# A change to a kernel

A Trainium2 kernel in raw Bass. Each change is traced through the code before it is run; then its result is given, and at the end why.

## The inputs

From the reference program:

~~~python
kernel_name = 'mk_gnn_resnorm_d2_gnn_r64_35e775'
_drawn_inputs = setup_inputs
def setup_inputs(seed: int=0):
    np.random.seed(seed)
    _w = jnp.asarray
    def _rec_inputs():
        import jax
        import jax.numpy as jnp
        _gk = jax.random.key(seed)
        x = -0.0002117 + 1 * jax.random.normal(jax.random.fold_in(_gk, 1), (100000, 256), jnp.float32)
        src = jax.random.randint(jax.random.fold_in(_gk, 2), (25000,), 0, 100000, jnp.int32)
        dst = jax.random.randint(jax.random.fold_in(_gk, 3), (25000,), 0, 100000, jnp.int32)
        _o = jnp.argsort(dst, stable=True)
        src = src[_o]
        dst = dst[_o]
        return (x, src, dst)
    x, src, dst = _rec_inputs()
    def _L0_gnn_setup():
        import jax, jax.numpy as jnp
        import numpy as np
        N_NODES = 100000
        N_EDGES = 25000
        D_IN = 256
        D_OUT = 256
        key = jax.random.key(seed)
        k1, k2, k3, k4 = jax.random.split(key, 4)
        x = jax.random.normal(k1, (N_NODES, D_IN), dtype=jnp.float32)
        edge_index = jax.random.randint(k2, (2, N_EDGES), 0, N_NODES, dtype=jnp.int64)
        W = jax.random.normal(k3, (D_OUT, D_IN), dtype=jnp.float32) * (1.0 / np.sqrt(D_IN))
        b = jax.random.normal(k4, (D_OUT,), dtype=jnp.float32) * 0.01
        return {'x': x, 'edge_index': edge_index, 'W': W, 'b': b}
    _L0_gnn_all = _L0_gnn_setup()
    _L0_gnn_in = {k: v for k, v in _L0_gnn_all.items() if k in ('W', 'b')}
    del _L0_gnn_all
    def _L1_gnn_setup():
        import jax, jax.numpy as jnp
        import numpy as np
        N = 100000
        E = 50000
        FIN = 256
        FOUT = 256
        K = 4
        key = jax.random.key(seed)
        k1, k2, k3 = jax.random.split(key, 3)
        x = jax.random.normal(k1, (N, FIN), dtype=jnp.float32)
        edge_index = jax.random.randint(k2, (2, E), 0, N, dtype=jnp.int32)
        stdv = 1.0 / np.sqrt(FIN * K)
        weights = jax.random.uniform(k3, (K, FIN, FOUT), dtype=jnp.float32, minval=-stdv, maxval=stdv)
        return {'x': x, 'edge_index': edge_index, 'weights': weights}
    _L1_gnn_all = _L1_gnn_setup()
    _L1_gnn_in = {k: v for k, v in _L1_gnn_all.items() if k in ('weights',)}
    del _L1_gnn_all
    return {'x': x, 'src': src, 'dst': dst, 'L0_gnn_W': _L0_gnn_in['W'], 'L0_gnn_b': _L0_gnn_in['b'], 'L1_gnn_weights': _L1_gnn_in['weights']}
def setup_inputs(seed=0):
    import zlib
    import numpy as np
    out = dict(_drawn_inputs(seed))
    spreads = {}
    factors = {'L0_gnn_b': 8.0}
    for name, (base, spread) in spreads.items():
        noise = np.random.default_rng([zlib.crc32(name.encode()), seed]).standard_normal(out[name].shape)
        drawn = base * np.exp(spread * noise) if base else spread * noise
        out[name] = jnp.asarray(drawn.astype(out[name].dtype))
    for name, factor in factors.items():
        out[name] = (out[name] * factor).astype(out[name].dtype)
    return out
~~~

## The kernel

This version passes the check below. Parts that the changes do not touch are left out, as marked.

~~~python
from contextlib import ExitStack
import concourse.bass as bass
from concourse import mybir
ALU = mybir.AluOpType
ACT = mybir.ActivationFunctionType
F32 = mybir.dt.float32
I32 = mybir.dt.int32
P = 128
EPS = 1e-5
def gnn_kernel(nc, x, src, dst, w0, b0, w1, out):
    N, D = x.shape
    E = src.shape[0]
    K = w1.shape[0]
    C = D // P
    G = 8
    NT = -(-(2 * E) // (P * G)) * G
    NB = NT // G
    A = 4
    PT = NT // A
# ... lines 20 to 28 left out
    DR = 4 * P
    ND = -(-N // DR)
    DU = 2
    assert D == 256 and K == 4 and EP * EF == E and NT % (A * 1) == 0 and PT <= P
    assert 2 * E <= NT * P <= NSORT and N < PAD and ND == 2 * NB * DU and 2 * EF <= FREE
    with ExitStack() as ctx:
        def sb(name, shape, dt=F32):
            return ctx.enter_context(nc.sbuf_tensor(name, shape, dt))
        def psum(name):
            return ctx.enter_context(nc.psum_tensor(name, [P, 512], F32))
        def sem(name):
            return ctx.enter_context(nc.semaphore(name))
# ... lines 41 to 50 left out
        eps = sb("eps", [P, 1])
# ... lines 52 to 93 left out
        got = sb("got", [P, G, D])
        own = sb("own", [P, G, D])
        key_bc = sb("key_bc", [P, G, P])
        eq = sb("eq", [P, G, P])
        agg = sb("agg", [P, G, D])
        x1 = sb("x1", [P, G, D])
        x1t = sb("x1t", [P, G, D])
        res = sb("res", [P, G, D])
# ... lines 102 to 104 left out
        firsts_t = sb("firsts_t", [P, C, NT])
        lasts_t = sb("lasts_t", [P, C, NT])
        seam_last = sb("seam_last", [P, A, D])
        seam_first = sb("seam_first", [P, A, D])
        seam_cnt = sb("seam_cnt", [P, 2, A])
        seam_cn = sb("seam_cn", [P, A])
        seam_agg = sb("seam_agg", [P, C, A, PT])
        seam_own = sb("seam_own", [P, A, D])
        seam_x1 = sb("seam_x1", [P, A, D])
        seam_x1t = sb("seam_x1t", [P, A, C, PT])
        seam_res = sb("seam_res", [P, A, D])
        dx = sb("dx", [P, DU, 4, D])
        dx1 = sb("dx1", [P, DU, 4, D])
        dx1t = sb("dx1t", [P, DU, 4, D])
        dy = sb("dy", [P, DU, 4, D])
# ... lines 120 to 125 stand in the diff
        const_set = sem("const_set")
        guard_set = sem("guard_set")
        signs_set = sem("signs_set")
# ... lines 129 to 172 left out
        r_copied = sem("r_copied")
        var_done = sem("var_done")
        std_done = sem("std_done")
# ... lines 176 to 186 stand in the diff
        dmul = sem("dmul")
        dadded = sem("dadded")
        dy_done = sem("dy_done")
# ... lines 190 to 207 left out
        class Steps:
            def __init__(self, eng, s, base=0):
                self.eng, self.s, self.base, self.n = eng, s, base, 0
            def did(self, ins):
                ins.then_inc(self.s, 1)
                self.n += 1
            def settle(self):
                self.eng.wait_ge(self.s, self.base + self.n)
        def col(t, a, j):
            return t[:, bass.ds(a + j, 1)]
# ... lines 218 to 230 left out
                    yield "flip", k
        STEP_V, FLIP_V = 7, 1
        moves = sum(kind != "flip" for kind, _ in network())
# ... lines 234 to 246 stand in the diff
            for h, (node, part) in enumerate(((src, dst), (dst, src))):
                for c, v in enumerate((node, part)):
                    sp.dma_start(edge_i[0:EP, c, h * EF:(h + 1) * EF],
# ... lines 250 to 269 left out
            def keys(gb, i):
                if not (isinstance(gb, int) and gb == 0):
                    sp.wait_ge(eq_done, G * gb)
                sp.dma_start(key_bc[:, :, :],
                             keys_dram[bass.ds(P + i * (G * P), G * P)].partition_broadcast(P)
                             ).then_inc(key_in, 16)
            def pair_rows(t, i, q):
                return t[bass.ds(i * (G * P) + 2 * q * P, 2 * P), :].rearrange("(t s) d -> s t d", s=P)
            def pair_x1t(i, q):
                return x1t_dram[bass.ds(i, 1), :, 2 * q * D:(2 * q + 2) * D].rearrange("a p f -> (a p) f")
# ... lines 280 to 282 left out
            def load_x1t(s, i, q):
                gb = s * NB + i
                if isinstance(gb, int) and gb == NB:
# ... lines 286 to 289 left out
            def store_rows(s, i, q):
                sp.wait_ge(r_copied, HP * (s * NB + i) + q + 1)
                sp.dma_start(pair_rows(rows_dram[3 - s], i, q), res[:, 2 * q:2 * q + 2, :]).then_inc(r_out[q], 16)
            def store_edges(i):
                sp.wait_ge(r_copied, HP * (3 * NB + i + 1))
# ... lines 295 to 337 stand in the diff
                load_x1t(1, 0, q)
            def later_stage(s, i, last=False):
                if not last:
                    keys(s * NB + i + 1, i + 1)
                elif s < 3:
                    keys((s + 1) * NB, 0)
                for q in range(HP):
                    if not last:
                        load_x1t(s, i + 1, q)
                    elif s < 3:
                        load_x1t(s + 1, 0, q)
                    if s < 3:
                        store_rows(s, i, q)
                if s == 3:
                    store_edges(i)
            for s in (1, 2, 3):
                with sp.Fori(0, NB - 1) as i:
                    later_stage(s, i)
                later_stage(s, NB - 1, last=True)
# ... lines 357 to 368 left out
            sp.wait_ge(dy_out[0], 32 * NB)
            sp.wait_ge(dy_out[1], 32 * NB)
# ... lines 371 to 374 left out
        def _(gp):
            gp.memset(ident[:, :], 0.0).then_inc(const_set, 1)
            gp.memset(ones[:, :], 1.0).then_inc(const_set, 1)
            gp.memset(eps[:, :], EPS).then_inc(const_set, 1)
# ... lines 379 to 390 left out
            def take(i, b, fields, nth):
                lo, hi = fields
                gp.tensor_copy(index_now[:, b, :, 0:hi - lo], index[:, bass.ds(G * i, G), lo:hi]).then_inc(idx_ready, 1)
# ... lines 394 to 431 left out
            def keep_starts(i, b):
                gp.wait_ge(start_in[b], (i - b) * (8 * G) + 16 * G)
                gp.tensor_copy(index[:, bass.ds(G * i, G), 5], start_now[:, b, :]).then_inc(starts_kept, 1)
            def first_stage(i, b, fresh, first):
                if not fresh:
                    keep_starts(i - 2, b)
                    gp.wait_ge(got_used, G * (i - 1))
                    gp.wait_ge(x1_done, HP * (i - 1))
                    gp.wait_ge(starts_kept, i - 1)
                take(i, b, (2, 5), i + (NB + 1))
                for j in range(G):
                    if not first:
                        gp.wait_ge(got_used, G * (i - 1) + j + 1)
                        gp.sem_inc(passed_g, 1)
                    gather(got[:, j, :], x[:, :], b, j, 0, "x", got_in[j])
                    if not first:
                        gp.wait_ge(x1_done, HP * (i - 1) + j // 2 + 1)
                        gp.sem_inc(passed_g, 1)
                    gather(own[:, j, :], x[:, :], b, j, 1, "x", own_in[j])
                    gather(start_now[:, b, j:j + 1], start_dram[:, :], b, j, 2, "place", start_in[b])
# ... lines 452 to 461 left out
            def later_stage(s, i, b, wait_half, last=False, do_gather=True, do_scatter=False):
# ... lines 463 to 482 left out
            for s in (1, 2, 3):
                if s == 3:
                    for u in range(DU):
                        gp.wait_ge(dy_out[u], 32 * NB)
# ... lines 487 to 497 left out
        def _(pe):
            pe.wait_ge(const_set, 4)
            pe.wait_ge(weights_in, 48)
            for c in range(C):
                for o in range(C):
                    mm = pe.transpose(bank[0][:, (c * C + o) * P:(c * C + o + 1) * P],
                                      w0_in[:, o, c * P:(c + 1) * P], ident[:, :])
            mm.then_inc(w0_turned, 1)
            pe.wait_ge(signs_set, 1)
            for n in range(LOGN - LOGF):
                mm = pe.transpose(bank[1 + n // 4][:, (n % 4) * P:(n % 4 + 1) * P], sign_row[:, n, :], ident[:, :])
            mm.then_inc(signs_turned, 1)
# ... lines 510 to 512 left out
            for kind, _ in network():
                if kind == "turn":
                    pe.wait_ge(sort_v, nv)
                    for h in range(3):
                        for a in range(A):
                            mm = pe.transpose(bank[h][:, a * P:(a + 1) * P], buf[:, h, a * P:(a + 1) * P], ident[:, :])
                    mm.then_inc(sort_turned, 1)
# ... lines 520 to 527 left out
            for n, t in enumerate((sort_out[:, 0, :], flag_x, whole_x, partner_x, dest_x, sort_out[:, 1, :], own_id_x, start_x)):
                for a in range(A):
                    mm = pe.transpose(bank[n][:, a * P:(a + 1) * P], t[:, a * P:(a + 1) * P], ident[:, :])
# ... lines 531 to 556 stand in the diff
                for q in range(HP):
                    if not first:
                        pe.wait_ge(r_copied, HP * (i - 1) + q + 1)
                    for j in (2 * q, 2 * q + 1):
                        pe.wait_ge(eq_done, G * i + j + 1)
                        pe.wait_ge(got_in[j], 16 * i + 16)
                        for c in range(C):
# ... lines 564 to 577 stand in the diff
                        for c in range(C):
# ... lines 579 to 585 stand in the diff
                    for j in (2 * q, 2 * q + 1):
                        for c in range(C):
                            mm = pe.transpose(bank[q][:, ((j % 2) * C + c) * P:((j % 2) * C + c + 1) * P],
                                              x1[:, j, c * P:(c + 1) * P], ident[:, :])
                    mm.then_inc(turned, 1)
                for q in range(HP):
                    pe.wait_ge(x1t_copied, HP * i + q + 1)
                    for j in (2 * q, 2 * q + 1):
                        for c in range(C):
# ... lines 595 to 611 stand in the diff
                pe.wait_ge(x1t_in[q], 16 * (gb - NB) + 16)
                for j in (2 * q, 2 * q + 1):
                    o = bank[q][:, (j % 2) * D:(j % 2 + 1) * D]
                    for c in range(C):
                        pe.matmul(o, own[:, j, c * P:(c + 1) * P], wk[:, 3 - s, c, :], start=(c == 0), stop=False)
                    if s == 3:
                        for c in range(C):
                            pe.matmul(bank[q][:, (j % 2) * D + c * P:(j % 2) * D + (c + 1) * P],
# ... lines 620 to 623 left out
                    mm = pe.matmul(o, eq[:, j, :], got[:, j, :], start=False, stop=True)
                    mm.then_inc(got_used, 1)
            def seam_first_stage():
# ... lines 627 to 629 left out
                pe.wait_ge(dadded, 4 * 2 * NB)
                pe.wait_ge(seam_mask, A)
                for c in range(C):
                    for a in range(A):
                        pe.transpose(bank[c][0:PT, a * P:(a + 1) * P], lasts_t[:, c, a:NT:A], ident[:, :])
                for a in range(A):
                    mm = pe.transpose(bank[5][0:PT, a * P:(a + 1) * P], count[:, a:NT:A], ident[:, :])
                mm.then_inc(sm_rows, 1)
                pe.wait_ge(sm_rows_c, 4)
                for c in range(C):
# ... lines 640 to 643 left out
                for b in range(A):
                    for a in range(A):
                        mm = pe.matmul(bank[4][0:PT, b:b + 1], seam_eq[0:PT, a, b, :],
                                       seam_cnt[0:PT, 1, a:a + 1], start=(a == 0), stop=(a == A - 1))
                mm.then_inc(sm_sum, 1)
                pe.wait_ge(sm_agg, C + 1)
                for a in range(A):
                    for c in range(C):
                        mm = pe.matmul(bank[a // 2][0:PT, (a % 2) * D:(a % 2 + 1) * D], seam_agg[:, c, a, :],
                                       w0t[:, c, :], start=(c == 0), stop=(c == C - 1))
                mm.then_inc(sm_h, 1)
                pe.wait_ge(sm_x1, 1)
                for a in range(A):
                    for c in range(C):
                        mm = pe.transpose(bank[2 + a // 2][:, ((a % 2) * C + c) * PT:((a % 2) * C + c + 1) * PT],
                                          seam_x1[0:PT, a, c * P:(c + 1) * P], ident[0:PT, 0:PT])
                mm.then_inc(sm_turned, 1)
                pe.wait_ge(sm_x1t, 2)
                for a in range(A):
                    for c in range(C):
                        mm = pe.matmul(bank[a // 2][0:PT, (a % 2) * D:(a % 2 + 1) * D], seam_x1t[:, a, c, :],
                                       wk[:, 3, c, :], start=(c == 0), stop=(c == C - 1))
                mm.then_inc(sm_r, 1)
            def seam(s):
                pe.wait_ge(r_copied, HP * NB * (s + 1))
                pe.wait_ge(sm_in, 32 * s)
                for a in range(A):
# ... lines 671 to 673 left out
                    for b in range(A):
                        mm = pe.matmul(o, seam_eq[0:PT, b, a, :], seam_last[0:PT, b, :], start=False, stop=(b == A - 1))
                mm.then_inc(sm_r, 1)
            dense_only(0, True)
            with pe.Fori(1, NB) as i:
                dense_only(i)
            first_stage(0, True)
            with pe.Fori(1, NB) as i:
                first_stage(i, False)
            seam_first_stage()
            for s in (1, 2, 3):
                pe.wait_ge(sm_res, s)
                with pe.Fori(0, NB) as i:
# ... lines 687 to 690 left out
        def _(act):
            HP = G // 2
            act.wait_ge(w0_turned, 1)
            act.copy(w0t[:, :, :].rearrange("p c d -> p (c d)"), bank[0][:, :]).then_inc(w0_copied, 1)
            act.wait_ge(signs_turned, 1)
            act.copy(signs[:, 0:4], bank[1][:, 0:4 * P:P]).then_inc(signs_copied, 1)
            act.copy(signs[:, 4:LOGN - LOGF], bank[2][:, 0:(LOGN - LOGF - 4) * P:P]).then_inc(signs_copied, 1)
            nv, nturn, ncopy, buf, other = SORT_V0, 0, 0, sort_a, sort_b
            for kind, _ in network():
                if kind == "turn":
                    nturn += 1
                    act.wait_ge(sort_turned, nturn)
                    for h in range(3):
                        act.copy(other[:, h, :], bank[h][:, :]).then_inc(sort_copied, 1)
                    ncopy += 3
                elif kind == "step":
                    act.wait_ge(sort_v, nv)
                    act.wait_ge(sort_copied, ncopy)
                    act.copy(other[:, 1:3, :], buf[:, 1:3, :]).then_inc(sort_copied, 1)
                    ncopy += 1
                nv += {"step": STEP_V, "flip": FLIP_V, "turn": 0}[kind]
                if kind != "flip":
# ... lines 713 to 719 stand in the diff
                        act.wait_ge(h_done, HP * (i - 1) + q + 1)
                    copy_pair(agg, q, agg_copied)
                    v = bank[q][:, :].rearrange("p (g c f) -> p c g f", g=2, c=C)
                    act.copy(firsts_t[:, :, bass.ds(G * i + 2 * q, 2)], v[:, :, :, 0]).then_inc(agg_copied, 1)
                    act.copy(lasts_t[:, :, bass.ds(G * i + 2 * q, 2)], v[:, :, :, P - 1]).then_inc(agg_copied, 1)
# ... lines 725 to 735 stand in the diff
                    act.wait_ge(turned, HP * i + q + 1)
# ... lines 737 to 750 stand in the diff
                if s < 3 or (isinstance(i, int) and i == 0):
                    act.wait_ge(r_out[q], 16 * gb)
                else:
                    act.wait_ge(y_done, HP * (i - 1) + q + 1)
                    act.wait_ge(edge_out, 32 * i)
                copy_pair(res, q, r_copied)
# ... lines 757 to 765 stand in the diff
                act.copy(dx1t[:, u, 2 * v:2 * v + 2, :].rearrange("p g d -> p (g d)"), bank[(5, 6, 7, 5)[n]][:, :]).then_inc(dx1t_copied, 1)
            def seam_first_stage():
                act.wait_ge(sm_rows, 1)
                for c in range(C):
                    act.copy(seam_last[0:PT, :, c * P:(c + 1) * P],
                             bank[c][0:PT, :].rearrange("p (a f) -> p a f", a=A)).then_inc(sm_rows_c, 1)
                v = bank[5][0:PT, :].rearrange("p (a f) -> p a f", a=A)
                act.copy(seam_cnt[0:PT, 0, :], v[:, :, 0]).then_inc(sm_rows_c, 1)
                act.copy(seam_cnt[0:PT, 1, :], v[:, :, P - 1]).then_inc(sm_rows_c, 1)
                seam_root(0)
                act.wait_ge(sm_turned, 1)
                for h in range(2):
                    act.copy(seam_x1t[:, 2 * h:2 * h + 2, :, :].rearrange("p a c f -> p (a c f)"),
                             bank[2 + h][:, 0:2 * C * PT]).then_inc(sm_x1t, 1)
                act.wait_ge(sm_r, 1)
                act.copy(seam_res[0:PT, 0:2, :].rearrange("p a d -> p (a d)"), bank[0][0:PT, :])
                act.copy(seam_res[0:PT, 2:4, :].rearrange("p a d -> p (a d)"), bank[1][0:PT, :]).then_inc(sm_res, 1)
# ... lines 783 to 800 stand in the diff
                    rows(s, i, q)
                    if s == 3 and q > 0:
# ... lines 803 to 805 left out
            for s in (1, 2, 3):
                later_stage(s, 0)
                with act.Fori(1, NB) as i:
# ... lines 809 to 811 left out
        def _(ve):
# ... lines 813 to 817 left out
            for n in range(LOGN - LOGF):
                v = sign_row[:, n, :].rearrange("p (b h j) -> p b h j", h=2, j=1 << n)
                ins = ve.memset(v[:, :, 1, :], -1.0)
            ins.then_inc(signs_set, 1)
# ... lines 822 to 829 left out
            sv = Steps(ve, sort_v)
            sv.did(ve.tensor_copy(sort_a[0:EP, 0, 0:2 * EF], edge_i[0:EP, 0, 0:2 * EF]))
            sv.did(ve.tensor_scalar(sort_a[0:EP, 2, 0:EF], edge_i[0:EP, 1, 0:EF], FLAG, None, ALU.add))
            sv.did(ve.tensor_copy(sort_a[0:EP, 2, EF:2 * EF], edge_i[0:EP, 1, EF:2 * EF]))
            ve.wait_ge(place_set, 1)
            sv.did(ve.tensor_scalar(sort_a[0:EP, 1, 0:EF], place_i[0:EP, 0:EF], float(EF), None, ALU.add))
# ... lines 836 to 886 left out
            ve.tensor_scalar(carry_a[:, :], zeros[:, 0:P], begin_x[:, FREE - 1:FREE], None, ALU.add).then_inc(carry_v, 1)
            ve.wait_ge(carry_turned, 1)
            ve.tensor_tensor_scan(carry_b[:, 1:P + 1], zeros[:, 0:P], bank[0][:, 0:P], 0.0, ALU.add, ALU.max).then_inc(carry_v, 1)
# ... lines 890 to 907 left out
            fv.did(ve.tensor_scalar(seam_d[:, :], kf, SKIP, None, ALU.add))
            fv.settle()
            fv.did(ve.scalar_tensor_tensor(seam_dest[:, 1, :], seam_a[:, :], -SKIP, seam_d[:, :], ALU.mult, ALU.add))
            fv.settle()
            fv.did(ve.tensor_scalar(seam_d[:, :], start_x[:, 0:FREE:P], SKIP, None, ALU.add))
            fv.settle()
            fv.did(ve.scalar_tensor_tensor(seam_dest[:, 0, :], seam_a[:, :], -SKIP, seam_d[:, :], ALU.mult, ALU.add))
            fv.did(ve.tensor_copy(seam_node[:, :], kf))
            ve.wait_ge(first_back, 16)
            for a in range(A):
                ins = ve.tensor_scalar(seam_eq[0:PT, a, :, :], first_bc[0:PT, :, :], key[0:PT, a * P + P - 1:a * P + P], None, ALU.is_equal)
            ins.then_inc(seam_facts, 1)
# ... lines 920 to 931 left out
            def equal(gb, i, flagged, js=range(G)):
                for j in js:
                    if j == js[0]:
                        ve.wait_ge(key_in, 16 * gb + 16)
                    if not (isinstance(gb, int) and gb == 0):
                        ve.wait_ge(got_used, G * (gb - 1) + j + 1)
                    if flagged:
                        ve.tensor_scalar(eq[:, j, :], key_bc[:, j, :], kcol[:, bass.ds(G * i + j, 1)],
                                         flagcol[:, bass.ds(G * i + j, 1)], ALU.is_equal, ALU.mult).then_inc(eq_done, 1)
                    else:
                        ve.tensor_scalar(eq[:, j, :], key_bc[:, j, :], kcol[:, bass.ds(G * i + j, 1)],
# ... lines 943 to 994 stand in the diff
                ve.wait_ge(cnt_copied, i + 1)
                for j in range(G):
# ... lines 997 to 1003 stand in the diff
                    if not first:
                        ve.wait_ge(turned, HP * (i - 1) + q + 1)
                    pair = slice(2 * q, 2 * q + 2)
                    st.did(ve.tensor_tensor(x1[:, pair, :].rearrange("p g d -> p (g d)"),
                                            own[:, pair, :].rearrange("p g d -> p (g d)"), bank[q][:, :], ALU.add))
                    st.settle()
                    for j in (2 * q, 2 * q + 1):
                        st.did(ve.bn_stats(stat[:, j, :], x1[:, j, :]))
                    st.settle()
                    plain_wait()
                    for j in (2 * q, 2 * q + 1):
                        ins = ve.bn_aggr(mv[:, j, :], stat[:, j, :])
                    ins.then_inc(var_done, 1)
                def norm(q):
                    ve.wait_ge(std_done, HP * i + q + 1)
                    pair = slice(2 * q, 2 * q + 2)
                    st.did(ve.reciprocal(rstd[:, pair], rstd[:, pair]))
                    st.settle()
                    st.did(ve.tensor_tensor(rstd[:, pair], rstd[:, pair], wholecol[:, bass.ds(G * i + 2 * q, 2)], ALU.mult))
                    st.settle()
                    for j in (2 * q, 2 * q + 1):
                        ins = ve.tensor_scalar(x1[:, j, :], x1[:, j, :], mv[:, j, 0:1], rstd[:, j:j + 1], ALU.subtract, ALU.mult)
                        if j % 2 == 0:
                            st.did(ins)
                    ins.then_inc(x1_done, 1)
                stats(0)
                for q in range(1, HP):
                    stats(q)
# ... lines 1032 to 1042 stand in the diff
            assert st.n == LN0, st.n
            with ve.Fori(1, NB - 1) as i:
                first_stage(i)
            first_stage(NB - 1, last=True)
            sm = Steps(ve, sm_v)
            def seam_norm(t_out, n):
                sm.settle()
                for a in range(A):
                    sm.did(ve.bn_stats(seam_stat[0:PT, a, :], t_out[0:PT, a, :]))
                sm.settle()
                for a in range(A):
                    ins = ve.bn_aggr(seam_mv[0:PT, a, :], seam_stat[0:PT, a, :])
                ins.then_inc(sm_var, 1)
                ve.wait_ge(sm_std, n + 1)
                sm.did(ve.reciprocal(seam_rstd[0:PT, :], seam_rstd[0:PT, :]))
                sm.settle()
                for a in range(A):
                    ins = ve.tensor_scalar(t_out[0:PT, a, :], t_out[0:PT, a, :], seam_mv[0:PT, a, 0:1],
                                           seam_rstd[0:PT, a:a + 1], ALU.subtract, ALU.mult)
                return ins
            ve.wait_ge(sm_sum, 1)
            for c in range(C):
                ve.tensor_tensor(seam_agg[:, c, :, :], bank[2 + c][:, 0:A * PT].rearrange("p (a q) -> p a q", a=A),
                                 firsts_t[:, c, :].rearrange("p (q a) -> p a q", a=A), ALU.add).then_inc(sm_agg, 1)
            ve.tensor_tensor(seam_cn[0:PT, :], bank[4][0:PT, 0:A], seam_cnt[0:PT, 0, :], ALU.add).then_inc(sm_agg, 1)
            ve.wait_ge(sm_agg, C + 1)
            ve.wait_ge(sm_own, 16 * A)
            for a in range(A):
                sm.did(ve.scalar_tensor_tensor(seam_own[0:PT, a, :], bias_bc[0:PT, :], seam_cn[0:PT, a:a + 1],
                                               seam_own[0:PT, a, :], ALU.mult, ALU.add))
            sm.settle()
            ve.wait_ge(sm_h, 1)
            for h in range(2):
                sm.did(ve.tensor_tensor(seam_x1[0:PT, 2 * h:2 * h + 2, :].rearrange("p a d -> p (a d)"),
                                        seam_own[0:PT, 2 * h:2 * h + 2, :].rearrange("p a d -> p (a d)"), bank[h][0:PT, :], ALU.add))
            seam_norm(seam_x1, 0).then_inc(sm_x1, 1)
            def seam(s):
# ... lines 1080 to 1082 left out
                for h in range(2):
                    ins = ve.tensor_tensor(seam_res[0:PT, 2 * h:2 * h + 2, :].rearrange("p a d -> p (a d)"),
# ... lines 1085 to 1087 left out
                if s == 3:
# ... lines 1089 to 1092 left out
                    ins = seam_norm(seam_res, 1)
                ins.then_inc(sm_res, 1)
# ... lines 1095 to 1100 left out
            def last_stage(i, last=False):
                st = Steps(ve, ln3_v, LN3 * i)
                def stats(q):
# ... lines 1104 to 1108 left out
                    for j in (2 * q, 2 * q + 1):
                        ins = ve.bn_aggr(mv[:, j, :], stat[:, j, :])
                    ins.then_inc(var_done, 1)
                def norm(q):
# ... lines 1113 to 1116 left out
                    for j in (2 * q, 2 * q + 1):
                        if not (isinstance(i, int) and i == 0):
                            ve.wait_ge(scattered[j], 16 * i)
                        ins = ve.tensor_scalar(x1[:, j, :], res[:, j, :], mv[:, j, 0:1], rstd[:, j:j + 1], ALU.subtract, ALU.mult)
                    ins.then_inc(y_done, 1)
# ... lines 1122 to 1156 left out
~~~

## The check

Each version is built for the chip and then run in the instruction-level simulator with its race detector on. The run must end, and the outputs must be finite and agree with the reference within bounds. A version can fail by a data race, a semaphore race, a deadlock, NaN or inf, wrong values, a read of memory that it has not written, or a refusal by the build. The simulator fills memory that was never written with NaN and refuses most reads of bytes that still belong to an earlier tile.

## Change 1, to the kernel above

~~~diff
--- before.py
+++ after.py
@@ -120,6 +120,7 @@
         dstat = sb("dstat", [P, DU, 2, 4, 6])
         dmv = sb("dmv", [P, DU, 2, 4, 2])
         drstd = sb("drstd", [P, DU, 2, 4])
+        dshift = sb("dshift", [P, DU, 2, 4])
         bank = [psum(f"bank{n}") for n in range(8)]
         edges_in = sem("edges_in")
         weights_in = sem("weights_in")
@@ -176,11 +177,12 @@
         y_done = sem("y_done")
         ln0_v = sem("ln0_v")
         ln3_v = sem("ln3_v")
-        dense_v = sem("dense_v")
+        dense_v = [[sem(f"dense_v{h}{u}") for u in range(DU)] for h in range(2)]
         dx_in = [sem(f"dx_in{u}") for u in range(DU)]
         dy_out = [sem(f"dy_out{u}") for u in range(DU)]
-        dvar = sem("dvar")
-        dstd = sem("dstd")
+        dvar = [sem(f"dvar{h}") for h in range(2)]
+        dstd = [sem(f"dstd{h}") for h in range(2)]
+        dscale = [sem(f"dscale{h}") for h in range(2)]
         dx1_done = sem("dx1_done")
         dturned = sem("dturned")
         dx1t_copied = sem("dx1t_copied")
@@ -234,13 +236,13 @@
         sort_out = (sort_a, sort_b)[moves % 2]
         SORT_V = sum({"step": STEP_V, "flip": FLIP_V, "turn": 0}[kind] for kind, _ in network()) + 5
         SORT_V0 = 5
-        def dense_base(s, i, u):
-            g = (s * NB + i) * DU + u
+        def dense_base(m, u):
+            g = m * DU + u
             if isinstance(g, int):
                 return max(N - (ND - g) * DR, 0)
             return g * DR + (N - ND * DR)
-        def dense_rows(t, s, i, u):
-            return t[bass.ds(dense_base(s, i, u), DR), :].rearrange("(p g) d -> p (g d)", g=4)
+        def dense_rows(t, m, u):
+            return t[bass.ds(dense_base(m, u), DR), :].rearrange("(p g) d -> p (g d)", g=4)
         @block.sync
         def _(sp):
             HP = G // 2
@@ -295,43 +297,49 @@
                 for h, p in enumerate((0, P - 1)):
                     sp.dma_start(edge_dram[bass.ds(G * i, G), h, :].rearrange("(a g) d -> a g d", a=1),
                                  res[p:p + 1, :, :]).then_inc(edge_out, 16)
-            def load_dense(r, i):
-                m = r * NB + i
+            def load_dense(m, u):
+                if not (isinstance(m, int) and m == 0):
+                    sp.wait_ge(dx1_done, DU * (m - 1) + u + 1)
+                sp.dma_start(dx[:, u, :, :].rearrange("p g d -> p (g d)"), dense_rows(x, m, u)).then_inc(dx_in[u], 16)
+            def store_dense(m, u):
+                sp.wait_ge(dy_done, DU * m + u + 1)
+                if isinstance(m, int) and m == 0 and u == 1:
+                    sp.wait_ge(dy_out[0], 16)
+                sp.dma_start(dense_rows(out, m, u), dy[:, u, :, :].rearrange("p g d -> p (g d)")
+                             ).then_inc(dy_out[u], 16)
+            for m in range(2):
                 for u in range(DU):
-                    if not (isinstance(m, int) and m == 0):
-                        sp.wait_ge(dx1_done, DU * (m - 1) + u + 1)
-                    sp.dma_start(dx[:, u, :, :].rearrange("p g d -> p (g d)"), dense_rows(x, r, i, u)).then_inc(dx_in[u], 16)
-            def store_dense(r, i):
-                m = r * NB + i
+                    load_dense(m, u)
+            for u in range(DU):
+                store_dense(0, u)
+                load_dense(2, u)
+            with sp.Fori(1, NB - 1) as i:
                 for u in range(DU):
-                    sp.wait_ge(dy_done, DU * m + u + 1)
-                    if isinstance(m, int) and m == 0 and u == 1:
-                        sp.wait_ge(dy_out[0], 16)
-                    sp.dma_start(dense_rows(out, r, i, u), dy[:, u, :, :].rearrange("p g d -> p (g d)")
-                                 ).then_inc(dy_out[u], 16)
-            load_dense(0, 0)
-            load_dense(0, 1)
-            store_dense(0, 0)
-            with sp.Fori(1, NB - 1) as i:
-                load_dense(0, i + 1)
-                store_dense(0, i)
-            load_dense(1, 0)
-            store_dense(0, NB - 1)
-            def first_stage(i, last=False):
-                if not last:
-                    keys(i + 1, i + 1)
-                    load_dense(1, i + 1)
-                else:
-                    keys(NB, 0)
+                    store_dense(i, u)
+                    load_dense(i + 2, u)
+            store_dense(NB - 1, 0)
+            load_dense(NB + 1, 0)
+            def first_stage(i, left):
+                m = i + NB
+                keys(i + 1, 0 if left == 0 else i + 1)
+                store_dense(m - 1, 1)
+                if left > 0:
+                    load_dense(m + 1, 1)
                 for q in range(HP):
                     store_x1t(i, q)
-                for q in range(HP):
-                    store_rows(0, i, q)
-                store_dense(1, i)
+                store_rows(0, i, 0)
+                store_rows(0, i, 1)
+                store_dense(m, 0)
+                store_rows(0, i, 2)
+                if left > 1:
+                    load_dense(m + 2, 0)
+                store_rows(0, i, 3)
             keys(0, 0)
-            with sp.Fori(0, NB - 1) as i:
-                first_stage(i)
-            first_stage(NB - 1, last=True)
+            with sp.Fori(0, NB - 2) as i:
+                first_stage(i, 2)
+            first_stage(NB - 2, 1)
+            first_stage(NB - 1, 0)
+            store_dense(2 * NB - 1, 1)
             for q in range(HP):
                 sp.wait_ge(x1t_out[q], 16 * NB)
             for q in range(HP):
@@ -531,26 +539,27 @@
             mm.then_inc(facts_turned, 1)
             pe.wait_ge(index_done, 1)
             HP = G // 2
-            DENSE_BANK = (5, 6, 7, 5)
-            def dense_turn(m, n, first=False):
+            def dense_bank(alone, n):
+                return bank[(5, 6, 7, 4 if alone else 5)[n]]
+            def dense_turn(m, n, alone=False, first=False):
                 u, v = n // 2, n % 2
                 if v == 0:
                     pe.wait_ge(dx1_done, DU * m + u + 1)
-                if n == 3:
+                if n == 3 and not alone:
                     pe.wait_ge(dadded, 4 * m + 1)
                 elif not first:
-                    pe.wait_ge(dadded, 4 * (m - 1) + (4 if n == 0 else n + 1))
+                    pe.wait_ge(dadded, 4 * (m - 1) + (4 if n == 0 and not alone else n + 1))
                 for g in (2 * v, 2 * v + 1):
                     for c in range(C):
-                        mm = pe.transpose(bank[DENSE_BANK[n]][:, ((g % 2) * C + c) * P:((g % 2) * C + c + 1) * P],
+                        mm = pe.transpose(dense_bank(alone, n)[:, ((g % 2) * C + c) * P:((g % 2) * C + c + 1) * P],
                                           dx1[:, u, g, c * P:(c + 1) * P], ident[:, :])
                 mm.then_inc(dturned, 1)
-            def dense_mul(m, n):
+            def dense_mul(m, n, alone=False):
                 u, v = n // 2, n % 2
                 pe.wait_ge(dx1t_copied, 4 * m + n + 1)
                 for g in (2 * v, 2 * v + 1):
                     for c in range(C):
-                        mm = pe.matmul(bank[DENSE_BANK[n]][:, (g % 2) * D:(g % 2 + 1) * D],
+                        mm = pe.matmul(dense_bank(alone, n)[:, (g % 2) * D:(g % 2 + 1) * D],
                                        dx1t[:, u, g, c * P:(c + 1) * P], wk[:, 0, c, :], start=(c == 0), stop=(c == C - 1))
                 mm.then_inc(dmul, 1)
             def first_stage(i, first):
@@ -564,14 +573,16 @@
                             mm = pe.matmul(bank[q][:, ((j % 2) * C + c) * P:((j % 2) * C + c + 1) * P],
                                            got[:, j, c * P:(c + 1) * P], eq[:, j, :], start=True, stop=True)
                         mm.then_inc(got_used, 1)
-                if not first:
+                if first:
+                    pe.wait_ge(dadded, 4 * NB)
+                else:
                     pe.wait_ge(cnt_copied, i)
                 for j in range(G):
                     mm = pe.matmul(bank[4][:, j:j + 1], eq[:, j, :], ones[:, :], start=True, stop=True)
                 mm.then_inc(cnt_done, 1)
                 m = i + NB
-                for n in range(3):
-                    dense_turn(m, n)
+                dense_turn(m, 0)
+                dense_turn(m, 1)
                 for q in range(HP):
                     pe.wait_ge(agg_copied, 3 * (HP * i + q + 1))
                     for j in (2 * q, 2 * q + 1):
@@ -579,7 +590,8 @@
                             mm = pe.matmul(bank[q][:, (j % 2) * D:(j % 2 + 1) * D],
                                            agg[:, j, c * P:(c + 1) * P], w0t[:, c, :], start=(c == 0), stop=(c == C - 1))
                     mm.then_inc(h_done, 1)
-                for n in range(2):
+                dense_turn(m, 2)
+                for n in range(3):
                     dense_mul(m, n)
                 for q in range(HP):
                     pe.wait_ge(x1_done, HP * i + q + 1)
@@ -595,17 +607,16 @@
                             mm = pe.matmul(bank[q][:, (j % 2) * D:(j % 2 + 1) * D],
                                            x1t[:, j, c * P:(c + 1) * P], wk[:, 3, c, :], start=(c == 0), stop=(c == C - 1))
                     mm.then_inc(r_done, 1)
-                dense_turn(m, 3)
-                dense_mul(m, 2)
-                dense_mul(m, 3)
+                    if q == 0:
+                        dense_turn(m, 3)
+                    elif q == 1:
+                        dense_mul(m, 3)
             def dense_only(m, first=False):
-                for n in range(3):
-                    dense_turn(m, n, first)
-                dense_mul(m, 0)
-                dense_mul(m, 1)
-                dense_turn(m, 3)
-                dense_mul(m, 2)
-                dense_mul(m, 3)
+                for u in range(DU):
+                    for n in (2 * u, 2 * u + 1):
+                        dense_turn(m, n, True, first)
+                    for n in (2 * u, 2 * u + 1):
+                        dense_mul(m, n, True)
             def slots(s, i, q):
                 gb = s * NB + i
                 pe.wait_ge(r_copied, HP * (gb - 1) + q + 1)
@@ -713,7 +724,7 @@
                     buf, other = other, buf
             def copy_pair(dst, q, w):
                 act.copy(dst[:, 2 * q:2 * q + 2, :].rearrange("p g d -> p (g d)"), bank[q][:, :]).then_inc(w, 1)
-            def first_stage(i, first):
+            def first_stage(i, first=False, last=False):
                 for q in range(HP):
                     act.wait_ge(got_used, G * i + 2 * q + 2)
                     if not first:
@@ -725,11 +736,15 @@
                 act.wait_ge(cnt_done, i + 1)
                 act.copy(count[:, bass.ds(G * i, G)], bank[4][:, 0:G]).then_inc(cnt_copied, 1)
                 m = i + NB
-                for u in range(DU):
-                    dense_root(m, u, 0)
-                for n in range(3):
-                    dense_copy(m, n)
+                dense_copy(m, 0)
+                dense_copy(m, 1)
                 for q in range(HP):
+                    if q == 0:
+                        dense_apply(m - 1, 1, 1)
+                    elif q == 1:
+                        dense_apply(m, 0, 1)
+                    elif q == 2:
+                        dense_copy(m, 2)
                     act.wait_ge(var_done, HP * i + q + 1)
                     act.activation(rstd[:, 2 * q:2 * q + 2], mv[:, 2 * q:2 * q + 2, 1], ACT.Sqrt, bias=eps[:, :]).then_inc(std_done, 1)
                 for q in range(HP):
@@ -737,14 +752,23 @@
                     if not first:
                         act.wait_ge(x1t_out[q], 16 * i)
                     copy_pair(x1t, q, x1t_copied)
+                dense_root(m, 1, 0)
                 for q in range(HP):
                     act.wait_ge(r_done, HP * i + q + 1)
                     if not first:
                         act.wait_ge(r_out[q], 16 * i)
                     copy_pair(res, q, r_copied)
-                dense_copy(m, 3)
-                for u in range(DU):
-                    dense_root(m, u, 1)
+                    if q == 0:
+                        dense_copy(m, 3)
+                        if not last:
+                            dense_root(m + 1, 0, 0)
+                    elif q == 1:
+                        dense_apply(m, 1, 0)
+                    elif q == 2 and not last:
+                        dense_apply(m + 1, 0, 0)
+                dense_root(m, 1, 1)
+                if not last:
+                    dense_root(m + 1, 0, 1)
             def rows(s, i, q):
                 gb = s * NB + i
                 act.wait_ge(got_used, G * gb + 2 * q + 2)
@@ -757,9 +781,18 @@
             def root(q, i):
                 act.wait_ge(var_done, HP * NB + HP * i + q + 1)
                 act.activation(rstd[:, 2 * q:2 * q + 2], mv[:, 2 * q:2 * q + 2, 1], ACT.Sqrt, bias=eps[:, :]).then_inc(std_done, 1)
-            def dense_root(m, u, h):
-                act.wait_ge(dvar, 2 * DU * m + DU * h + u + 1)
-                act.activation(drstd[:, u, h, :], dmv[:, u, h, :, 1], ACT.Sqrt, bias=eps[:, :]).then_inc(dstd, 1)
+            def dense_root(m, h, u):
+                act.wait_ge(dvar[h], DU * m + u + 1)
+                act.activation(drstd[:, u, h, :], dmv[:, u, h, :, 1], ACT.Sqrt, bias=eps[:, :]).then_inc(dstd[h], 1)
+            def dense_apply(m, h, u):
+                act.wait_ge(dscale[h], DU * m + u + 1)
+                if h == 0 and not (isinstance(m, int) and m == 0):
+                    act.wait_ge(dadded, 4 * (m - 1) + 2 * u + 2)
+                t, t_out, done = ((dx, dx1, dx1_done), (dy, dy, dy_done))[h]
+                for g in range(4):
+                    ins = act.activation(t_out[:, u, g, :], t[:, u, g, :], ACT.Identity,
+                                         bias=dshift[:, u, h, g:g + 1], scale=drstd[:, u, h, g:g + 1])
+                ins.then_inc(done, 1)
             def dense_copy(m, n):
                 u, v = n // 2, n % 2
                 act.wait_ge(dturned, 4 * m + n + 1)
@@ -783,18 +816,35 @@
             def seam_root(n):
                 act.wait_ge(sm_var, n + 1)
                 act.activation(seam_rstd[0:PT, :], seam_mv[0:PT, :, 1], ACT.Sqrt, bias=eps[0:PT, :]).then_inc(sm_std, 1)
-            def dense_only(m):
-                for u in range(DU):
-                    dense_root(m, u, 0)
-                for n in range(4):
-                    dense_copy(m, n)
-                for u in range(DU):
-                    dense_root(m, u, 1)
-            with act.Fori(0, NB) as i:
+            def dense_only(m, last=False):
+                dense_copy(m, 2)
+                dense_copy(m, 3)
+                dense_root(m, 1, 0)
+                dense_root(m + 1, 0, 0)
+                dense_apply(m, 1, 0)
+                dense_apply(m + 1, 0, 0)
+                if not last:
+                    dense_copy(m + 1, 0)
+                    dense_copy(m + 1, 1)
+                dense_root(m, 1, 1)
+                dense_root(m + 1, 0, 1)
+                if not last:
+                    dense_apply(m, 1, 1)
+                    dense_apply(m + 1, 0, 1)
+            for u in range(DU):
+                dense_root(0, 0, u)
+            for u in range(DU):
+                dense_apply(0, 0, u)
+            dense_copy(0, 0)
+            dense_copy(0, 1)
+            with act.Fori(0, NB - 1) as i:
                 dense_only(i)
-            first_stage(0, True)
-            with act.Fori(1, NB) as i:
-                first_stage(i, False)
+            dense_only(NB - 1, last=True)
+            first_stage(0, first=True)
+            with act.Fori(1, NB - 1) as i:
+                first_stage(i)
+            first_stage(NB - 1, last=True)
+            dense_apply(2 * NB - 1, 1, 1)
             seam_first_stage()
             def later_stage(s, i):
                 for q in range(HP):
@@ -943,52 +993,47 @@
                                          None, ALU.is_equal).then_inc(eq_done, 1)
             def plain_wait():
                 ve.sem_inc(passed_v, 1)
-            DENSE_V = 2 * DU * (4 + 1)
-            def dense_stats(dv, t, u, h, m):
+            def dense_stats(m, h, u, alone=False):
+                if h == 0:
+                    ve.wait_ge(dx_in[u], 16 * m + 16)
+                else:
+                    if not (isinstance(m, int) and m == 0):
+                        ve.wait_ge(dy_out[u], 16 * m)
+                    for v in range(2):
+                        ve.wait_ge(dmul, 4 * m + 2 * u + v + 1)
+                        n = 2 * u + v
+                        ve.tensor_tensor(dy[:, u, 2 * v:2 * v + 2, :].rearrange("p g d -> p (g d)"),
+                                         dx1[:, u, 2 * v:2 * v + 2, :].rearrange("p g d -> p (g d)"),
+                                         bank[(5, 6, 7, 4 if alone else 5)[n]][:, :], ALU.add).then_inc(dadded, 1)
+                    ve.wait_ge(dadded, 4 * m + 2 * u + 2)
+                t = (dx, dy)[h]
                 for g in range(4):
-                    dv.did(ve.bn_stats(dstat[:, u, h, g, :], t[:, u, g, :]))
-                dv.settle()
+                    ins = ve.bn_stats(dstat[:, u, h, g, :], t[:, u, g, :])
+                ins.then_inc(dense_v[h][u], 1)
+                ve.wait_ge(dense_v[h][u], 2 * m + 1)
                 plain_wait()
                 for g in range(4):
                     ins = ve.bn_aggr(dmv[:, u, h, g, :], dstat[:, u, h, g, :])
-                ins.then_inc(dvar, 1)
-            def dense_norm(dv, t, t_out, u, h, m):
-                ve.wait_ge(dstd, 2 * DU * m + DU * h + u + 1)
-                dv.did(ve.reciprocal(drstd[:, u, h, :], drstd[:, u, h, :]))
-                dv.settle()
-                for g in range(4):
-                    ins = ve.tensor_scalar(t_out[:, u, g, :], t[:, u, g, :], dmv[:, u, h, g, 0:1], drstd[:, u, h, g:g + 1],
-                                           ALU.subtract, ALU.mult)
-                return ins
-            def dense_add(dv, m, u, first):
-                if not first:
-                    ve.wait_ge(dy_out[u], 16 * m)
-                for v in range(2):
-                    ve.wait_ge(dmul, 2 * DU * m + 2 * u + v + 1)
-                    ve.tensor_tensor(dy[:, u, 2 * v:2 * v + 2, :].rearrange("p g d -> p (g d)"),
-                                     dx1[:, u, 2 * v:2 * v + 2, :].rearrange("p g d -> p (g d)"),
-                                     bank[(5, 6, 7, 5)[2 * u + v]][:, :], ALU.add).then_inc(dadded, 1)
-                ve.wait_ge(dadded, 4 * m + 2 * u + 2)
-                dense_stats(dv, dy, u, 1, m)
-            def dense_begin(m, first=False):
-                dv = Steps(ve, dense_v, DENSE_V * m)
+                ins.then_inc(dvar[h], 1)
+            def dense_scales(m, h, u):
+                ve.wait_ge(dstd[h], DU * m + u + 1)
+                ve.reciprocal(drstd[:, u, h, :], drstd[:, u, h, :]).then_inc(dense_v[h][u], 1)
+                ve.wait_ge(dense_v[h][u], 2 * m + 2)
+                ve.scalar_tensor_tensor(dshift[:, u, h, :], dmv[:, u, h, :, 0], -1.0, drstd[:, u, h, :],
+                                        ALU.mult, ALU.mult).then_inc(dscale[h], 1)
+            def dense_only(m):
                 for u in range(DU):
-                    ve.wait_ge(dx_in[u], 16 * m + 16)
-                    dense_stats(dv, dx, u, 0, m)
-                for u in range(DU):
-                    if not first:
-                        ve.wait_ge(dturned, 4 * (m - 1) + 2 * u + 2)
-                    dense_norm(dv, dx, dx1, u, 0, m).then_inc(dx1_done, 1)
-                return dv
-            def dense_end(dv, m, first=False):
-                for u in range(DU):
-                    dense_add(dv, m, u, first)
-                for u in range(DU):
-                    dense_norm(dv, dy, dy, u, 1, m).then_inc(dy_done, 1)
-                assert dv.n == DENSE_V, dv.n
-            dense_end(dense_begin(0, True), 0, True)
+                    dense_stats(m, 1, u, True)
+                    dense_stats(m + 1, 0, u)
+                    dense_scales(m, 1, u)
+                    dense_scales(m + 1, 0, u)
+            for u in range(DU):
+                dense_stats(0, 0, u)
+            for u in range(DU):
+                dense_scales(0, 0, u)
+            dense_only(0)
             with ve.Fori(1, NB) as i:
-                dense_end(dense_begin(i), i)
+                dense_only(i)
             LN0 = G + HP * (1 + 2 + 1 + 1 + 1)
             def first_stage(i, first=False, last=False):
                 st = Steps(ve, ln0_v, LN0 * i)
@@ -997,7 +1042,6 @@
                     ve.wait_ge(own_in[j], 16 * i + 16)
                     st.did(ve.scalar_tensor_tensor(own[:, j, :], bias_bc[:, :], count[:, bass.ds(G * i + j, 1)],
                                                    own[:, j, :], ALU.mult, ALU.add))
-                dv = dense_begin(i + NB)
                 def stats(q):
                     st.settle()
                     ve.wait_ge(h_done, HP * i + q + 1)
@@ -1032,11 +1076,19 @@
                     norm(q - 1)
                 norm(HP - 1)
                 ve.wait_ge(cnt_done, i + 1)
-                if last:
-                    equal(NB, 0, False)
-                else:
-                    equal(i + 1, i + 1, True)
-                dense_end(dv, i + NB)
+                m = i + NB
+                for u in range(DU):
+                    dense_stats(m, 1, u)
+                    if u == 0:
+                        if last:
+                            equal(NB, 0, False)
+                        else:
+                            equal(i + 1, i + 1, True)
+                    if not last:
+                        dense_stats(m + 1, 0, u)
+                    dense_scales(m, 1, u)
+                    if not last:
+                        dense_scales(m + 1, 0, u)
                 return st
             equal(0, 0, True)
             st = first_stage(0, True)
~~~

### Trace

1. The hunks, in the diff's order.
- SBUF gains `dshift` [P,2,2,4]. `dense_v` becomes four semaphores, `dvar` and `dstd` two each, and `dscale` is new.
- `dense_base` and `dense_rows` take one index m instead of s and i.
- SP: loads and stores go per u, loads running up to two steps ahead, interleaved with row stores.
- PE: piece 3 uses bank 4 when alone. `dense_turn` and `dense_mul` are reordered, and the first stage waits `dadded` 4*NB.
- ACT: new `dense_apply` (Identity) writes dx1 and dy. Roots and copies are reordered.
- VE: the norms become `dense_scales`, and statistics for m+1 run beside those for m.

2. Constants: NT = 49*8 = 392, NB = 49, ND = 196, so m runs 0..97. With DR = 512, bases are 0 (clamped from -352), 160, 672 and so on. The integer and register forms agree: g=2 gives 100000-194*512 = 672 and 1024-352 = 672. Rows overlap only between (0,0) and (0,1), and the `dy_out[0], 16` wait for m=0, u=1 is kept.

3. Is every piece loaded and stored once? The prologue loads m=0,1 then 2. `Fori(1, 48)` stores 1..47 and loads 3..49. Then (48,0) is stored and (50,0) loaded. Stage 0 stores (48,1), loads (50,1), stores (49,0), loads (51,0). Stage 46 has m=95 and loads (96,1), (97,0). Stage 47 loads (97,1). Stage 48 stores (96,1), (97,0), and the tail stores (97,1). Each `dy_out[u]` reaches 16*98 = 1568 = 32*49, matching the final wait. Complete.

4. Could dx be overwritten while read? `load_dense(m,u)` waits `dx1_done` 2(m-1)+u+1. ACT increments it at the end of `dense_apply(m-1,0,u)`, which waited `dscale[0]`, hence VE's statistics on that dx. Apply order is (m,0,0), (m,0,1), so the count identifies the piece.

5. Could dx1 be overwritten under PE or VE? Apply for m waits `dadded` 4(m-1)+2u+2. Those adds followed `dmul`, which followed both transposes. The removed VE wait on `dturned` is covered. VE now reads dx1 written by ACT: its `dmul` wait reaches back through PE's `dx1_done` wait, so the write is ordered first.

6. dy: VE adds m only after `dy_out[u]` 16*m. Apply waits `dscale[1]`, works in place on identical elements, then increments `dy_done`; the store waits for that. Increments run u=0, u=1 for each m, including (m-1,1) before (m,0) across stages.

7. Small tiles: only the last of four `bn_stats` increments `dense_v[h][u]`. Is the wait enough? VE is strict FIFO in the Trainium skill's PSUM material, and the last one's completion stands behind the others. Each m adds two increments: 2m+1 after statistics, 2m+2 after reciprocal. All come from VE with a wait after each, so no other increment can satisfy one. The skill warns that DRAIN does not protect a same-engine read-after-write. Here `bn_aggr` waits 2m+1 and the shift operation waits 2m+2 before reading `drstd`.

8. Reuse of `drstd` and `dshift`: the next root follows `dvar[h]` for m+1. For h=0 that followed dx_in, the load and `dx1_done`; for h=1, dy_out, the store and `dy_done`. So the old apply has completed. `dmv` is rewritten after the same chain, while `dstat` reuse follows `dvar`, root and `dstd`.

9. Values and operands: shift = (mean * -1) * rstd, and Identity computes x*rstd + shift = (x-mean)*rstd. ScalarE accepts per-partition [P,1] bias and scale operands. Every byte of `dshift[:,u,h,:]` is written before `dscale` permits a read. It adds 64 bytes; the full SBUF total cannot be formed from the printed lines.

10. Banks while alone: pieces use 5, 6, 7, 4. Turn n waits `dadded` 4(m-1)+n+1, the previous use of that bank. The multiply waits `dx1t_copied` and the adds wait `dmul`. Bank 4 is also the count bank: at the first stage PE waits 4*49 = 196, past the piece-3 add of m=48. Later stages keep `cnt_copied`. Piece 3 in bank 5 waits 4m+1, and the next piece 0 waits 4m+4. Initial use of bank 4 follows `index_done`; the lines freeing facts are omitted, so no missing access can be shown there.

11. dx1t reuse: `dense_copy(m,n)` waits its own dturned. On PE, that turn follows the old multiply in program order, and the Trainium skill's TensorE page says matmuls complete in order. Copy increments remain 0,1,2,3.

12. Does the lone loop deadlock? At m=0, PE turns 0,1 and multiplies them, then turns 2,3. ACT copies 2,3 and waits `dvar[1]` 1. VE adds u=0 and computes statistics for (0,1,0) and (1,0,0), whose input was preloaded. ACT roots and applies both. SP can store (0,0) and load (2,0). VE then has pieces 2,3 available; ACT copies (1,0),(1,1), whose turns need `dx1_done` 3 and `dadded` 1,2, all available. The final pair follows. A middle m=20 repeats this: VE's dx_in for (21,1) came from SP trip 19. At m=48 the deferred applies become those of first stage 0.

13. First stage 0, m=49: SP loads key batch 1 after eq_done 8, then waits for apply(48,1,1). ACT reaches it after the aggregate and piece-0,1 copies, before the first root. At q=1 apply(49,0,1) uses scales from the lone VE loop. PE finishes all h products before turn 2; ACT copies piece 2 before the q=2 root, so `dense_mul` 2 proceeds. No x1 wait blocks that copy beyond q=1, which h products already feed.

14. Tail of that stage: could root(49,1,0) wait on a later copy? VE adds 5 and 6 after dmul 197,198, both issued. `equal` has its keys and got_used. dx_in[0] for m=50 was issued before the stage. PE turn 3 waits dadded 197, then ACT copies it after residual q=0. PE mul 3 follows q=1. Stats (49,1,1) need dy_out[1] through m=48, stored early by SP. Roots u=1 wait no apply not yet issued. Stage 20 has the same edges. Stage 48 skips m+1 on VE and ACT, and apply(97,1,1) precedes the last store. The cycle question closes.

15. Counts: dvar, dstd and dscale per h have one increment per (m,u), with thresholds 2m+u+1. SP key waits stay G*gb, and last-stage keys use slot 0. The eq rewrite keeps cnt_done as well as got_used.

16. Weighing: no fault was reached. The riskiest new access is ACT overwriting dx1 while VE's residual add may still read it; `act.wait_ge(dadded, 4 * (m - 1) + 2 * u + 2)` closes it. Residual doubt lies in omitted totals and omitted bank releases. The forecast is that it passes.

Verdict before the run: it passes the check (chance of passing: 88 in 100).

### Result

The version failed with a data race.

~~~text
PsumBankConflict: PSUM bank conflict (core 0): Activation READ(bank5) and the earlier DVE READ(bank5) both use PSUM bank 5, partitions 0-31, and nothing orders them: the earlier instruction is DVE instruction #1068 and engine Activation is only synchronized with DVE instructions through #1067.
Prior Instruction I-6115 : DVE TensorTensor wait:S[dmul]>=1 out=[dt.float32@dy_set:[[2048, 128], [1, 512]]] in=[dt.float32@dx1_set:[[2048, 128], [1, 512]], dt.float32@bank5_set:[[512, 128], [1, 512]]] op=AluOpType.add  update:S[dadded]++1
Current Instruction I-3756 : ACT TensorCopy wait:S[dturned]>=R[Activation_tmp_3753] out=[dt.float32@dx1t_set+1536:[[2048, 128], [1, 512]]] in=[dt.float32@bank5_set:[[512, 128], [1, 512]]]  update:S[dx1t_copied]++1
~~~

## Trying a fix

ACT reads bank 5 into `dx1t` at element 1536, which is (u=1, v=1), piece 3. The earlier DVE add writes `dy` at element 0 from bank 5, piece 0. In the lone loop the change moves piece 3 to bank 4: `dense_bank(alone, n)` on PE and `4 if alone else 5` in `dense_stats`. `dense_copy` still takes `(5, 6, 7, 5)[n]`. PE's lone `dense_turn` for piece 3 no longer waits `dadded` 4*m + 1, so `dturned` does not order ACT behind that add. ACT would also copy piece 0's product instead of the transposes. The copy must use the producer's bank; restoring PE's wait would leave wrong data. Only `dense_only` copies piece 3 alone; pieces 0 to 2 and the first stage already agree.

~~~diff
--- before.py
+++ after.py
@@ -794,8 +794,9 @@
                                          bias=dshift[:, u, h, g:g + 1], scale=drstd[:, u, h, g:g + 1])
                 ins.then_inc(done, 1)
-            def dense_copy(m, n):
+            def dense_copy(m, n, alone=False):
                 u, v = n // 2, n % 2
                 act.wait_ge(dturned, 4 * m + n + 1)
-                act.copy(dx1t[:, u, 2 * v:2 * v + 2, :].rearrange("p g d -> p (g d)"), bank[(5, 6, 7, 5)[n]][:, :]).then_inc(dx1t_copied, 1)
+                act.copy(dx1t[:, u, 2 * v:2 * v + 2, :].rearrange("p g d -> p (g d)"),
+                         bank[(5, 6, 7, 4 if alone else 5)[n]][:, :]).then_inc(dx1t_copied, 1)
             def seam_first_stage():
                 act.wait_ge(sm_rows, 1)
@@ -818,6 +819,6 @@
                 act.activation(seam_rstd[0:PT, :], seam_mv[0:PT, :, 1], ACT.Sqrt, bias=eps[0:PT, :]).then_inc(sm_std, 1)
             def dense_only(m, last=False):
-                dense_copy(m, 2)
-                dense_copy(m, 3)
+                dense_copy(m, 2, True)
+                dense_copy(m, 3, True)
                 dense_root(m, 1, 0)
                 dense_root(m + 1, 0, 0)
~~~

PE, ACT and VE now all use bank 4 for the lone piece 3. ACT's read follows `dturned`, PE's multiply follows `dx1t_copied`, and the add follows `dmul`. The next turn waits `dadded` 4*(m - 1) + 4, and the count matmuls wait 4 * NB. No semaphore count or space total changes. The remaining risk is a second fault behind the first, in the reordered first stage or in omitted lines; the printed waits show none. Chance of passing: 88 in 100.

The patched version passed the check.

The pass confirms that ACT's lone piece-3 copy was the fault; the patched version was not run on a chip. It cures the fault by reading the bank that PE wrote. It adds no wait and gives up neither an overlap nor a part of the change. The `True` for piece 2 leaves that copy at bank 7, so it changes nothing.

## Why change 1 failed

The deciding rule is that two engines may not use one bank and quadrant unordered, two reads included; it comes from the message and the Trainium skill's PSUM page. That page has overlapping ScalarE and VectorE reads raise a collision and return wrong data, so a chip can meet the fault. Even where the two reads do not overlap in time, the copy takes piece 0's product from bank 5 in place of piece 3's transposes, so the result would be wrong. Before the change, turn 3's wait for `dadded` 4m+1 ordered the copy after the piece-0 add.

The trace in hindsight. Step 10 went wrong. It listed banks "5, 6, 7, 4" for the lone pieces and covered the rest with "The multiply waits `dx1t_copied` and the adds wait `dmul`". It took ACT's copy to use the same bank as PE and VE. Reading the `dense_copy` line beside `dense_bank(alone, n)` would have shown the mismatch.

Steps 11 and 12 visited the same copy but checked only its semaphore counts and its place in the order. Step 11 stopped at the `dx1t` side of the copy, and "ACT copies 2,3" in step 12 never asked from where.

Step 16's "no fault was reached" falls with this, and its riskiest access, the dx1 overwrite, was not the one that failed. The thresholds 196 at the first stage in step 10 and 197 for turn 3 in step 14 hold, and the patched version passes with both unchanged.

To carry over. When a change moves a PSUM piece to another bank, list every engine that writes or reads that piece, including helpers outside the diff's changed lines, and compare the bank each one indexes. If the move also drops a wait, check which accesses that wait had ordered through other engines.
